# A change to a kernel

A Trainium2 kernel in raw Bass. Each change is traced through the code before it is run; then its result is given, and at the end why.

## The inputs

The reference program's inputs, by name, type and shape:

~~~text
x: float32 [64, 64, 512]
cond_2048: float32 [64, 512]
L0_cond_W_emb: float32 [512, 1024]
L0_cond_b_emb: float32 [1024]
L0_cond_g_norm: float32 [512]
L0_cond_W_qkv: float32 [512, 1536]
L0_cond_g_q: float32 [32]
L0_cond_g_k: float32 [32]
L0_cond_W_out: float32 [512, 512]
L2_cond_W_ih: float32 [512, 1536]
L2_cond_W_hh: float32 [512, 1536]
L2_cond_b_ih: float32 [1536]
L2_cond_b_hh: float32 [1536]
L3_cond_coupling: float32 [512, 512]
L3_cond_bias: float32 [512]
~~~

## The kernel

This version passes the check below. Parts that the changes do not touch are left out, as marked.

~~~python
from contextlib import ExitStack
import concourse.bass as bass
from concourse import mybir
ALU = mybir.AluOpType
ACT = mybir.ActivationFunctionType
AX = mybir.AxisListType
F32 = mybir.dt.float32
F16 = mybir.dt.float16
I32 = mybir.dt.int32
WS = 64.0
PART = 128
EPS = 1e-6
# ... lines 13 to 15 left out
HEADS = 16
# ... lines 17 to 35 left out
        self.before = half - 1 if u == 0 else half
    def later(self, d, count):
        n = self.n + d
        return None if isinstance(n, int) and n >= count else n
def need(eng, sem, value):
# ... lines 41 to 47 stand in the diff
    DH = D // HEADS
    NPAIR = B // 2
    TOK = 2 * T
    assert TOK == PART and KC == 4 and B == 64 and T == 64
    with ExitStack() as ctx:
        def sb(name, shape, dt=F32, stack=ctx):
            return stack.enter_context(nc.sbuf_tensor(name, shape, dt))
        def sem(name, stack=ctx):
            return stack.enter_context(nc.semaphore(name))
        XR = sb("XR", [PART, KC, B, T])
        condT = sb("condT", [PART, KC, B])
        ident = sb("ident", [PART, PART])
        Wx = sb("Wx", [PART, 2, KC, G3], F16)
        later = dict(
            Wih=Wx, Whh=sb("Whh", [PART, 2, KC, G3], F16), Cp=sb("Cp", [PART, 2, KC, D], F16),
            seedRZ=sb("seedRZ", [PART, 2, KC, B]), seedN=sb("seedN", [PART, 2, KC, B]),
            biasF=sb("biasF", [PART, KC, B]), alphas=sb("alphas", [PART, 1]), pshift=sb("pshift", [PART, 1]))
        banks = dict(
            psA=ctx.enter_context(nc.psum_tensor("psA", [PART, 2, D], F32)), psB=ctx.enter_context(nc.psum_tensor("psB", [PART, 2, D], F32)),
            psQ=ctx.enter_context(nc.psum_tensor("psQ", [PART, 3, D], F32)), psO=ctx.enter_context(nc.psum_tensor("psO", [PART, KC, PART], F32)))
        names = ("wih_in marked seeded_rz seeded_n xs_hi xs_ready gi_done rz_done gn_done sig_done an_done bn_done nn_done d_done zd_done h_done "
                 "hs_hi hs_ready X3_done X3b_done V_done W_done Z_done PA_done Q4_done E1_done E2_done T_done B3_done E3_done S_step P_step "
                 "th_done ts_hi ts_ready sq_done w_done r_done f_done q_done qp_done Q_done P_done ob_done")
        S = {n: sem("s_" + n) for n in names.split()}
        x2_done, x2_first = sem("x2_done"), sem("x2_first")
        ts_ = sb("ts", [PART, 2, KC, B], F16)
        first4 = sb("first4", [PART, 4, KC, B])
# ... lines 75 to 85 stand in the diff
    DH = D // HEADS
    NP = B // 2
    N0, N1, N2, N3 = (Pair(NP - d, (NP - d) // 2, (NP - d) % 2) for d in (1, 2, 3, 4))
    FIRST2 = [Pair(n, 0, n) for n in range(2)]
# ... lines 90 to 93 left out
    def sb(name, shape, dt=F32):
        return ctx.enter_context(nc.sbuf_tensor(name, shape, dt))
    def sem(name):
        return sems.enter_context(nc.semaphore(name))
# ... lines 98 to 100 left out
    WT = sb("WT", [PART, KC, 2, B])
    lidx, gqk = sb("lidx", [PART, 1]), sb("gqk", [PART, 1])
    Vt = [sb(f"Vt{u}", [PART, 2, D], F16) for u in range(2)]
    vT, brz = sb("vT", [PART, 10 * KC + 2]), sb("brz", [PART, 2 * KC])
# ... lines 105 to 107 left out
    halves = front[:, 2:4, :].rearrange("p v n -> p (v n)").bitcast(F16).rearrange("p (h i s k) -> p h i s k", h=2, i=2, k=T)
    xa = front[:, 4, :].rearrange("p (c b t) -> p c b t", c=KC, b=2)
    sq = front[:, 5:7, :]
    xn = [front[:, 7 + u, :].bitcast(F16).rearrange("p (i c n) -> p i c n", i=2, c=KC) for u in range(2)]
# ... lines 112 to 122 stand in the diff
    PT = sb("PT", [PART, 2, 2, KC, PART], F16)
    oT = sb("oT", [PART, 2, KC, PART], F16)
    x1 = sb("x1", [PART, 2, 2, KC, 2, T], F16)
    rows = [sb(f"rows{u}", [PART, KC, D], F16) for u in range(2)]
    um = [sb(f"um{u}", [PART, KC, 2, T]) for u in range(2)]
    room = [sb(f"room{u}", [PART, KC * D])[:, :] for u in range(2)]
    E = [room[u][:, 0:KC * D // 2].bitcast(F16).rearrange("p (c n) -> p c n", c=KC) for u in range(2)]
    wo32, cp32 = (r.rearrange("p (c n) -> p c n", c=KC) for r in room)
    stage, split32 = ([room[v][:, (2 + k) * D:(3 + k) * D] for k in range(2)] for v in range(2))
    split = [a.bitcast(F16).rearrange("p (i n) -> p i n", i=2) for a in split32]
    x1_last = [a.rearrange("p v n -> p (v n)").bitcast(F16).rearrange("p (v i c b t) -> p v i c b t", v=2, i=2, c=KC, b=2)
# ... lines 134 to 138 left out
    condtok, igt = (front[0:B, 2 + u, :] for u in range(2))
# ... lines 140 to 143 left out
    psA, psB, psQ, psO = (banks[n] for n in ("psA", "psB", "psQ", "psO"))
    psL = [psQ[:, b, :].rearrange("p (c v t) -> p c v t", v=2, c=KC) for b in range(2)]
    psW = psQ[:, 2, 0:KC * B].rearrange("p (c b) -> p c b", c=KC)
    Elast = [room[u][:, KC * D // 2:].bitcast(F16).rearrange("p (c n) -> p c n", c=KC) for u in range(2)]
    psF0, th0 = (psA[:, n, 0:KC * B].rearrange("p (c b) -> p c b", c=KC) for n in range(2))
    psE = psQ[:, 0, :].rearrange("p (m b) -> p m b", m=2 * KC)
# ... lines 150 to 153 left out
    def last_use(eng, p):
        if p.n == N2.n:
            eng.wait_ge(rs_T, NP)
# ... lines 157 to 163 stand in the diff
        return p.n + 1 if p.n < 2 else p.n - NP + 5
    def of_b(p, b):
# ... lines 166 to 172 stand in the diff
    w1_T, emb_done = sem("w1_T"), sem("emb_done")
    wq_hi, wq_ready, w_scaled = (sem(n) for n in ("wq_hi", "wq_ready", "w_scaled"))
    wv_hi, wv_ready, mod_ready, gain_step = (sem(n) for n in ("wv_hi", "wv_ready", "mod_ready", "gain_step"))
    x_in = [sem(f"x_in{u}") for u in range(2)]
    xr_in = [sem(f"xr_in{u}") for u in range(4)]
    rows_in = [sem(f"rows_in{u}") for u in range(2)]
    um_first, us_first = sem("um_first"), sem("us_first")
    last_blank, x1_moved, last_moved = sem("last_blank"), sem("x1_moved"), sem("last_moved")
    ssx_done, ms_done, lm_done, guess_done, rs_step = (
        sem(n) for n in ("ssx_done", "ms_done", "lm_done", "guess_done", "rs_step"))
    rs_T, xr_done, xa_done, xb_done = sem("rs_T"), sem("xr_done"), sem("xa_done"), sem("xb_done")
    xn_hi, xn_ready = sem("xn_hi"), sem("xn_ready")
# ... lines 185 to 190 stand in the diff
    mix0_done, mix_done, o_hi, o_ready = sem("mix0_done"), sem("mix_done"), sem("o_hi"), sem("o_ready")
    proj_done, x1_done, x1_hi, x1_ready = sem("proj_done"), sem("x1_done"), sem("x1_hi"), sem("x1_ready")
    e_built, samp_done, um_done, us_done = (sem(n) for n in ("e_built", "samp_done", "um_done", "us_done"))
    cp_in, wo_in, wo_plus, wo_hi, wo_lo, cp_hi, cp_lo, wr_hi, wr_lo = (
        sem(n) for n in ("cp_in", "wo_in", "wo_plus", "wo_hi", "wo_lo", "cp_hi", "cp_lo", "wr_hi", "wr_lo"))
    wr_in = [sem(f"wr_in{k}") for k in range(2)]
    ph_done, pl_done, pt_in, exp_half = sem("ph_done"), sem("pl_done"), sem("pt_in"), sem("exp_half")
    wih_out = [sem(f"wih_out{u}") for u in range(2)]
    def wq_piece(k, i):
        return Wqkv[:, i, k % KC, k // KC * D:(k // KC + 1) * D]
# ... lines 201 to 210 left out
    def wr_free(eng, k):
        if k >= 3 * KC + 2:
            eng.wait_ge(wih_out[k % 2], (k - 3 * KC) // 2 * 16)
    def pairs_at(i):
        def pair(d):
            n = i + d
            return Pair(n, n // 2, n % 2) if 0 <= n < NP else None
# ... lines 218 to 222 left out
    def _(sp):
        def load_x(p):
            need(sp, rs_T, p.n - 1)
            sp.dma_start(xtok[p.u][:, :], x[bass.ds(p.n * 2, 2), :, :].rearrange("b t d -> (b t) d")).then_inc(x_in[p.u], 16)
            sp.dma_start(of_pair(p).rearrange("p c b t -> p c (b t)"), x_turned[p.n, :, :, :]).then_inc(xr_in[p.n % 4], 16)
        def load_rows(p, b):
            need(sp, e_built, p.n * 2 + b - 1)
            sp.dma_start(rows[b][:, :, :].rearrange("p c n -> p (c n)"), rows_dram[bass.ds(p.n * 2 + b, 1), :, :]
                         .rearrange("a c n -> (a c n)").partition_broadcast(PART)).then_inc(rows_in[b], 16)
        def move_x1(p):
            x1 = x1_of(p)
            if p.n == 0:
                sp.wait_ge(last_blank, 1)
            if p.n >= N2.n:
                sp.wait_ge(last_blank, p.n - N2.n + 2)
            sp.wait_ge(x1_ready, p.n + 1)
# ... lines 239 to 243 left out
            sp.dma_start(x1[PART - 1:PART, 1, :, 0:KC - 1, :, :].rearrange("p i c b t -> p i (c b t)"),
                         x1[0:1, 0, :, 1:KC, :, :].rearrange("p i c b t -> p i (c b t)")).then_inc(moved, 16)
        def load_wr(k):
            if k < 2:
                sp.wait_ge(cp_lo, KC)
                sp.wait_ge(wo_lo, KC)
            need(sp, wr_lo, k - 1)
            sp.dma_start(stage[k % 2], wr_source(k)).then_inc(wr_in[k % 2], 16)
        def turn_p(p, h):
            sp.wait_ge(pl_done, p.n * 2 + h + 1)
# ... lines 254 to 259 stand in the diff
            sp.dma_start(wih_dram[n // 3 * PART:(n // 3 + 1) * PART, :, n % 3 * D:(n % 3 + 1) * D], split[k % 2][:, :, :])\
                .then_inc(wih_out[k % 2], 16)
        def load_wih(g):
            sp.wait_ge(qkv_done, (NP - 1) * 3 + g + 1)
            if g == 0:
                for u in range(2):
                    sp.wait_ge(wih_out[u], 3 * KC // 2 * 16)
            for i in range(2):
                sp.dma_start(Wih[:, i, :, g * D:(g + 1) * D],
                             wih_dram[:, i, g * D:(g + 1) * D].rearrange("(c p) n -> p c n", p=PART)).then_inc(S_["wih_in"], 16)
        def slot(pair, i):
# ... lines 271 to 275 left out
            if i == 2:
                sp.wait_ge(rows_ready, 1)
                sp.dma_start(rows_dram.rearrange("b c n -> b (c n)"), i0h.rearrange("b c n -> b (c n)")).then_inc(rows_out, 16)
                sp.wait_ge(rows_out, 16)
            if i == NP - 1:
# ... lines 281 to 285 left out
            if i == NP - 1:
                load_wih(1)
                load_wih(2)
            if 0 <= i + 1 - WR_FROM < WR_PIECES:
# ... lines 290 to 295 stand in the diff
        for c in range(KC):
            sp.dma_start(we32[c], W_emb[c * PART:(c + 1) * PART, :]).then_inc(wemb_in[c], 16)
# ... lines 298 to 304 stand in the diff
        load_x(THIRD)
        sp.wait_ge(emb_done, 1)
        sp.dma_start(cp32, coupling_turned.rearrange("(c p) n -> p c n", p=PART)).then_inc(cp_in, 16)
        sp.dma_start(wo32, W_out.rearrange("(c p) n -> p c n", p=PART)).then_inc(wo_in, 16)
        run(sp, slot)
# ... lines 310 to 317 left out
    def _(pool):
        nc.gpsimd.memset(ident[:, :], 0.0).then_inc(consts, 1)
# ... lines 320 to 332 left out
        def low_wv(k):
            pool.wait_ge(wv_hi, k - 2 * KC + 1)
            nc.gpsimd.tensor_tensor(wq_piece(k, 1), wq32_piece(k), wq_piece(k, 0), ALU.subtract).then_inc(wv_ready, 1)
        def add_one_to_wo():
            pool.wait_ge(wo_in, 16)
            for c in range(KC):
                d = wo32[:, c, c * PART:(c + 1) * PART]
                nc.gpsimd.tensor_tensor(d, d, ident[:, :], ALU.add).then_inc(wo_plus, 1)
        def low_wo(c):
            pool.wait_ge(wo_hi, c + 1)
            nc.gpsimd.tensor_tensor(Wo[:, 1, c, :], wo32[:, c, :], Wo[:, 0, c, :], ALU.subtract).then_inc(wo_lo, 1)
# ... lines 344 to 363 left out
        def low_halves(p):
            for h in range(2):
                pool.wait_ge(ph_done, p.n * 2 + h + 1)
                nc.gpsimd.tensor_tensor(halves[:, h, 1, :, :], S[:, 8 * h:8 * h + 8, :], halves[:, h, 0, :, :], ALU.subtract).then_inc(pl_done, 1)
        def low_x1(p):
# ... lines 369 to 372 left out
            nc.gpsimd.tensor_tensor(x1[:, 0, 1, :, :, :].rearrange("p c b t -> p c (b t)"), of_pair(p).rearrange("p c b t -> p c (b t)"),
                                    x1[:, 0, 0, :, :, :].rearrange("p c b t -> p c (b t)"), ALU.subtract).then_inc(x1_ready, 1)
# ... lines 375 to 381 left out
        def low_x(p):
            pool.wait_ge(xn_hi, p.n + 1)
            nc.gpsimd.tensor_tensor(xn[p.u][:, 1, :, :], xa[:, :, :, :].rearrange("p c b t -> p c (b t)"), xn[p.u][:, 0, :, :],
                                    ALU.subtract).then_inc(xn_ready, 1)
# ... lines 386 to 415 left out
        nc.gpsimd.tensor_tensor(hs0[:, 1, :, :], condT[:, :, :], hs0[:, 0, :, :], ALU.subtract).then_inc(S_["hs_ready"], 1)
# ... lines 417 to 428 left out
        nc.gpsimd.tensor_tensor(xs0[:, 1, :], XR[:, :, :, 0].rearrange("p c b -> p (c b)"), xs0[:, 0, :], ALU.subtract)\
            .then_inc(S_["xs_ready"], 1)
        pool.wait_ge(S_["xs_hi"], 2)
        nc.gpsimd.tensor_tensor(xs1[:, 1, :], XR[:, :, :, 1].rearrange("p c b -> p (c b)"), xs1[:, 0, :], ALU.subtract)\
            .then_inc(S_["xs_ready"], 1)
        add_taps(N0, 0, FIRST_T)
        add_taps(N0, 1, FIRST_T)
    @block.scalar
    def _(act):
# ... lines 438 to 443 stand in the diff
            need(act, ms_done, p.n)
            need(act, ssq_done, (p.n - 2) * 2)
# ... lines 446 to 454 stand in the diff
                a(o, t).then_inc(qk_hi, 1)
        def high_wr(k):
            act.wait_ge(wr_in[k % 2], 16 * (k // 2 + 1))
# ... lines 458 to 478 left out
        def squares_qk(p, n):
            act.wait_ge(qkv_done, p.n * 3 + n + 1)
            need(act, ssq_done, p.n * 2 + n - 1)
            if n == 1:
                act.wait_ge(ssx_done, min(p.n + 3, NP))
            a(sq[:, n, :], psQ[:, n, :], ACT.Square).then_inc(sq_done, 1)
# ... lines 485 to 490 left out
        def high_v(p):
            act.wait_ge(qkv_done, p.n * 3 + 3)
            need(act, mix_done, p.n - 1)
            a(Vt[p.u][:, 0, :], psQ[:, 2, :]).then_inc(v_hi, 1)
        def high_halves(p, h):
            act.wait_ge(p_done, p.n * 2 + h + 1)
            need(act, pt_in, p.n * 32)
            a(halves[:, h, 0, :, :], S[:, 8 * h:8 * h + 8, :]).then_inc(ph_done, 1)
        def high_p(p, h):
            act.wait_ge(p_T, p.n - N2.n)
            need(act, mix_done, p.n)
            a(PT[:, h, 0, :, :], psA[:, h, :].rearrange("p (j n) -> p j n", n=PART)).then_inc(pt_hi, 1)
        def exps(p, lo, hi):
            act.wait_ge(mn_done, p.n + 1)
            need(act, pl_done, p.n * 2)
            for s in range(lo, hi):
                e = a(S[:, s, :], psB[:, s // 8, s % 8 * T:(s % 8 + 1) * T], ACT.Exp, scale=-1.0, bias=mn[:, s:s + 1],
                      accum_out=den[:, s:s + 1])
                if s == HEADS // 2 - 1:
                    e.then_inc(exp_half, 1)
            if hi == HEADS:
                e.then_inc(exp_done, 1)
        def exps_at_once(p):
            act.wait_ge(sub_done, short(p))
            a(S[:, :, :], S[:, :, :], ACT.Exp, scale=-1.0).then_inc(exp_done, 1)
# ... lines 516 to 527 left out
                act.wait_ge(w1_T, 1)
            a(x1[:, 0, 0, :, :, :].rearrange("p c b t -> p c (b t)"), of_pair(p).rearrange("p c b t -> p c (b t)")).then_inc(x1_hi, 1)
        def high_x(p):
            act.wait_ge(xb_done, p.n + 1)
# ... lines 532 to 540 stand in the diff
                squares_qk(pair(0), 1)
            if i > 0:
                if p := pair(2):
                    squares_x(p)
# ... lines 545 to 559 left out
            if i == 0:
                high_cp(0)
            if (p := pair(-1)) and p.n > 1:
                exps(p, 0, 2)
# ... lines 564 to 575 stand in the diff
            if i == 1:
                high_cp(2)
            if 0 <= i - WR_FROM < WR_PIECES:
                high_wr(i - WR_FROM)
            if p := pair(-1):
                if p.n < 2:
                    high_halves(p, 0)
                high_halves(p, 1)
        act.wait_ge(condT_in, 16)
# ... lines 585 to 600 left out
        high_wv(2 * KC)
        high_wv(2 * KC + 1)
        high_wq(2 * KC + 2)
# ... lines 604 to 618 stand in the diff
        act.wait_ge(sc_done, NP)
        a(hs0[:, 0, :, :], condT[:, :, :]).then_inc(S_["hs_hi"], 1)
        high_p(N1, 0)
        high_p(N1, 1)
        exps_at_once(N0)
# ... lines 624 to 637 left out
    @block.vector
    def _(dve):
        v = nc.vector
# ... lines 641 to 653 stand in the diff
            need(dve, xn_ready, p.n)
            v.tensor_tensor(xa[:, :, :, :].rearrange("p c b t -> p c (b t)"), of_pair(p).rearrange("p c b t -> p c (b t)"),
                            rsT.unsqueeze(1).broadcast_to([PART, KC, PART]), ALU.mult).then_inc(xr_done, 1)
        def build(p, b):
            dve.wait_ge(rows_in[b], p.n * 16 + 16)
            if p.n < NP - 1:
                need(dve, samp_done, p.n * 2 + b - 1)
            elif b == 1:
# ... lines 662 to 669 left out
        def means(cols, qk, x):
            if x:
                dve.wait_ge(ssx_done, x.n + 1)
            if qk:
                dve.wait_ge(ssq_done, qk.n * 2 + 2)
            v.tensor_scalar(ms[:, cols], ss[:, cols], 1.0 / DH, EPS * WS * WS, ALU.mult, ALU.add).then_inc(ms_done, 1)
        def newton(k, cols):
            m, r, t = ms[:, cols], rs[:, cols], rt[:, cols]
            dve.wait_ge(guess_done, k + 1)
            v.tensor_tensor(t, r, r, ALU.mult).then_inc(rs_step, 1)
            dve.wait_ge(rs_step, k * STEPS + 1)
            v.scalar_tensor_tensor(out=t, in0=t, scalar=-0.5, in1=m, op0=ALU.mult, op1=ALU.mult).then_inc(rs_step, 1)
            dve.wait_ge(rs_step, k * STEPS + 2)
            v.scalar_tensor_tensor(out=r, in0=t, scalar=1.5, in1=r, op0=ALU.add, op1=ALU.mult).then_inc(rs_step, 1)
        def sums_qk(p, n):
            dve.wait_ge(sq_done, p.n * 2 + n + 1)
            v.tensor_reduce(ss[:, n * HEADS:(n + 1) * HEADS], sq[:, n, :].rearrange("p (h d) -> p h d", d=DH), AX.X, ALU.add)\
# ... lines 687 to 697 stand in the diff
        def low_p(p, h):
            dve.wait_ge(pt_hi, (p.n - N1.n) * 2 + h + 1)
            lo = v.tensor_tensor(PT[:, h, 1, :, :], psA[:, h, :].rearrange("p (j n) -> p j n", n=PART),
                                 PT[:, h, 0, :, :], ALU.subtract)
            if h == 1:
                lo.then_inc(pt_ready, 1)
        def least(p):
            dve.wait_ge(sc_done, p.n + 1)
            v.tensor_reduce(mn[:, :], psB[:, :, :].rearrange("p h (s k) -> p (h s) k", k=T), AX.X, ALU.min).then_inc(mn_done, 1)
        def subtract_least(p):
# ... lines 708 to 712 left out
            v.tensor_tensor(S[:, :, :], psB[:, :, :].rearrange("p h (s k) -> p (h s) k", k=T),
                            mn[:, :].unsqueeze(2).broadcast_to([PART, HEADS, T]), ALU.subtract).then_inc(sub_done, 1)
# ... lines 715 to 739 left out
        def low_o(p):
            dve.wait_ge(o_hi, p.n + 1)
            v.tensor_tensor(oT[:, 1, :, :], psO[:, :, :], oT[:, 0, :, :], ALU.subtract).then_inc(o_ready, 1)
        def residual(p):
            dve.wait_ge(proj_done, p.n + 1)
            r = of_pair(p).rearrange("p c b t -> p c (b t)")
            v.scalar_tensor_tensor(out=r, in0=psO[:, :, :], scalar=1.0 / (WS * WS), in1=r,
                                   op0=ALU.mult, op1=ALU.add).then_inc(x1_done, 1)
        def low_wq(k):
            dve.wait_ge(wq_hi, k + 1 if k < 2 * KC else k - 1)
            v.scalar_tensor_tensor(out=wq_piece(k, 1), in0=wq32_piece(k), scalar=WS, in1=wq_piece(k, 0),
                                   op0=ALU.mult, op1=ALU.subtract).then_inc(wq_ready, 1)
        def low_we(c):
            dve.wait_ge(we_hi, c + 1)
            v.scalar_tensor_tensor(out=We[1][:, c, :], in0=we32[c], scalar=WS, in1=We[0][:, c, :],
                                   op0=ALU.mult, op1=ALU.subtract).then_inc(we_lo, 1)
        def low_cp(c):
            dve.wait_ge(cp_hi, c + 1)
            v.scalar_tensor_tensor(out=Cp[:, 1, c, :], in0=cp32[:, c, :], scalar=WS, in1=Cp[:, 0, c, :],
                                   op0=ALU.mult, op1=ALU.subtract).then_inc(cp_lo, 1)
        def low_wr(k):
            dve.wait_ge(wr_hi, k + 1)
            wr_free(dve, k)
# ... lines 763 to 769 stand in the diff
            dve.wait_ge(grid_step, 2)
            v.tensor_scalar(ix, ix, float(D - 1), None, ALU.min).then_inc(grid_step, 1)
        def grid_middle():
# ... lines 773 to 776 left out
        def grid_back():
# ... lines 778 to 780 left out
            v.tensor_tensor(i0, ir, igt, ALU.subtract).then_inc(grid_step, 1)
        def grid_rows():
            dve.wait_ge(grid_step, 7)
            v.tensor_scalar(i0, i0, float(D - 2), None, ALU.min).then_inc(grid_step, 1)
            dve.wait_ge(grid_step, 8)
            for c in range(KC):
                last = v.tensor_scalar(i0h[:, c, :], i0, 1.0, float(-c * PART), ALU.mult, ALU.add)
            last.then_inc(rows_ready, 1)
        def grid_weight():
            v.tensor_tensor(w1, ix, i0, ALU.subtract).then_inc(w1_ready, 1)
        def weights_of_taps():
            dve.wait_ge(w1_T, 1)
            v.tensor_copy(WT[:, :, 1, :], psW)
            v.tensor_scalar(WT[:, :, 0, :], psW, -1.0, 1.0, ALU.mult, ALU.add).then_inc(wt_done, 1)
        def modulation():
# ... lines 796 to 799 left out
            v.scalar_tensor_tensor(out=modA[:, :, :], in0=psE[:, 0:KC, :], scalar=1.0 / WS, in1=along(bemb[:, 0:KC]),
                                   op0=ALU.mult, op1=ALU.add).then_inc(gain_step, 1)
            v.scalar_tensor_tensor(out=modB[:, :, :], in0=psE[:, KC:2 * KC, :], scalar=1.0 / WS, in1=along(bemb[:, KC:2 * KC]),
                                   op0=ALU.mult, op1=ALU.add).then_inc(mod_ready, 1)
            dve.wait_ge(gain_step, 2)
            v.scalar_tensor_tensor(out=modA[:, :, :], in0=modA[:, :, :], scalar=1.0, in1=along(gnorm[:, :]),
                                   op0=ALU.add, op1=ALU.mult).then_inc(mod_ready, 1)
        def modulate_first(p):
            dve.wait_ge(xr_done, 1)
            for mod, op, done in ((modA, ALU.mult, xa_done), (modB, ALU.add, xb_done)):
# ... lines 810 to 813 left out
                    dve.wait_ge(xa_done, 1)
        def low_x_first(p):
            dve.wait_ge(xn_hi, 1)
# ... lines 817 to 825 stand in the diff
            v.tensor_tensor(brz[:, :], bihT[:, 0:2 * KC], bhhT[:, 0:2 * KC], ALU.add).then_inc(gain_step, 1)
            v.tensor_scalar(seedN[:, 0, :, :], along(bhhT[:, 2 * KC:3 * KC], KC), WS, None, ALU.mult)
            v.tensor_scalar(seedN[:, 1, :, :], along(bihT[:, 2 * KC:3 * KC], KC), WS, None, ALU.mult)
            v.tensor_scalar(biasF[:, :, :], along(biasT[:, :], KC), 1.0, None, ALU.mult)
            dve.wait_ge(gain_step, 3)
            v.tensor_scalar(seedRZ[:, :, :, :].rearrange("p g c b -> p (g c) b"), along(brz[:, :], 2 * KC), WS, None, ALU.mult)
        def slot(pair, i):
            x, qk, tap = pair(2), pair(0), pair(-3)
            cols = QK_X if x else QK
            if p := pair(1):
# ... lines 836 to 844 stand in the diff
                grid_back()
            if i == 2:
                grid_rows()
            sums_qk(qk, 0)
# ... lines 849 to 859 left out
            means(cols, qk, x)
# ... lines 861 to 865 left out
            scale_qk(qk)
            if i == 0:
                low_cp(0)
            if (p := pair(-1)) and p.n > 1:
# ... lines 870 to 875 stand in the diff
                    invert_sum(p, 0)
                invert_sum(p, 1)
            if p := pair(-2):
                residual(p)
            low_v(qk)
# ... lines 881 to 891 left out
        v.tensor_tensor(cond16[:, 1, :, :], condT[:, :, :], cond16[:, 0, :, :], ALU.subtract).then_inc(cond_lo, 1)
# ... lines 893 to 911 left out
        for k in range(KC + 1, 2 * KC):
            low_wq(k)
        for k in range(2 * KC + 2, 3 * KC):
# ... lines 915 to 922 stand in the diff
        sums_qk(N0, 1)
        means(QK, N0, None)
        newton(NP + 1, QK)
        scale_qk(N0)
# ... lines 927 to 934 stand in the diff
        residual(N2)
        low_v(N0)
        least(N0)
# ... lines 938 to 962 left out
        v.tensor_tensor(ts_[:, 1, :, :], th0, ts_[:, 0, :, :], ALU.subtract).then_inc(S_["ts_ready"], 1)
        weigh_last_taps(0)
        weigh_last_taps(1)
    @block.tensor
    def _(pe):
        mm = nc.tensor.matmul
# ... lines 969 to 978 stand in the diff
                pe.wait_ge(xn_ready, p.n + 1)
            if n == 0:
                need(pe, qn_done, p.n * 2 - 1)
                need(pe, um_done, p.n * 2 - 7)
            elif n == 1:
                need(pe, qn_done, p.n * 2)
# ... lines 985 to 989 left out
            for c in range(KC):
                if p.n == 0 and n == 2 and c < 2:
                    pe.wait_ge(wv_ready, c + 1)
                elif p.n == 0:
                    pe.wait_ge(wq_ready, n * KC + c + 1 - (2 if n == 2 else 0))
                for t, (i, j) in enumerate(TERMS):
                    last = mm(psQ[:, n, :], xn[p.u][:, i, c, :], Wqkv[:, j, c, n * D:(n + 1) * D],
                              start=(c == 0 and t == 0), stop=(c == KC - 1 and t == 2))
# ... lines 998 to 1004 stand in the diff
                last = nc.tensor.transpose(psA[:, j // 4, j % 4 * PART:(j % 4 + 1) * PART],
# ... lines 1006 to 1012 stand in the diff
            for c in range(4):
                for b in range(2):
                    for t, (i, j) in enumerate(TERMS):
# ... lines 1016 to 1022 stand in the diff
            pe.wait_ge(e_built, p.n * 2 + b + 1)
            if p.n in (N2.n, N0.n):
                pe.wait_ge(last_moved, 48 if p.n == N2.n else 96)
            else:
                pe.wait_ge(x1_moved, min(p.n + 1, N2.n + 1) * 48)
            late = p.later(3, NP)
            need(pe, qn_done, NP * 2 if late is None else late * 2 + b + 1)
            need(pe, um_done, p.n * 2 + b - 1)
            o = psL[b]
            for m in range(KC):
                for c in range(KC):
                    for i in range(2):
                        last = mm(o[:, m, :, :], E_of(p, b)[:, c, m * PART:(m + 1) * PART], x1_of(p)[:, :, i, c, b, :],
                                  start=(c == 0 and i == 0), stop=(c == KC - 1 and i == 1))
            last.then_inc(samp_done, 1)
        def sample_last(b, tap):
            if tap:
                pe.wait_ge(last_moved, 96)
            else:
                pe.wait_ge(x1_ready, NP)
                pe.wait_ge(e_built, N0.n * 2 + b + 1)
                pe.wait_ge(um_done, N0.n * 2 + b - 1)
            for m in range(KC):
                for c in range(KC):
                    for i in range(2):
                        last = mm(psL[b][:, m, tap, :], E_of(N0, b)[:, c, m * PART:(m + 1) * PART], x1_of(N0)[:, tap, i, c, b, :],
                                  start=(c == 0 and i == 0), stop=(c == KC - 1 and i == 1))
            if tap:
                last.then_inc(samp_done, 1)
        def mix(p, b):
# ... lines 1053 to 1061 left out
            rows_ = slice(b * T, (b + 1) * T)
            for c in range(KC):
                for t, (i, k) in enumerate(TERMS):
                    for r in range(4):
                        h = 4 * c + r
                        last = mm(psO[r * DH:(r + 1) * DH, c, b * T:(b + 1) * T],
                                  Vt[p.u][rows_, i, h * DH:(h + 1) * DH],
                                  PT[rows_, r // 2, k, c, (r % 2) * T:(r % 2 + 1) * T], start=(t == 0), stop=(t == 2))
            last.then_inc(mix_done if b else mix0_done, 1)
        def proj(p):
# ... lines 1072 to 1074 left out
            for m in range(KC):
                for c in range(KC):
                    for t, (i, j) in enumerate(TERMS):
                        last = mm(psO[:, m, :], Wo[:, i, c, m * PART:(m + 1) * PART], oT[:, j, c, :],
                                  start=(c == 0 and t == 0), stop=(c == KC - 1 and t == 2))
            last.then_inc(proj_done, 1)
        def turn_rs(p):
# ... lines 1082 to 1084 left out
            nc.tensor.transpose(rsT, rs[:, X].broadcast_to([PART, PART]), ident[:, :]).then_inc(rs_T, 1)
        def embed(c):
            for term in TERMS[0:2], TERMS[2:3]:
                pe.wait_ge(we_lo if term[0][0] else we_hi, c + 1)
                for m in range(2 * KC):
                    for i, j in term:
                        last = mm(psE[:, m, :], We[i][:, c, m * PART:(m + 1) * PART], cond16[:, j, c, :],
                                  start=(c == 0 and m == 0 and (i, j) == (0, 0)), stop=(c == KC - 1 and i == 1), skip_group_check=True)
            return last
        def turn_w1():
            pe.wait_ge(w1_ready, 1)
            pe.wait_ge(v_ready, 3)
            for c in range(KC):
                last = nc.tensor.transpose(psW[:, c, :], w1[:, c * PART:(c + 1) * PART], ident[0:B, 0:B])
            last.then_inc(w1_T, 1)
        def cell_from_condition(part):
# ... lines 1101 to 1105 left out
            for g in range(part * KC, (part + 1) * KC):
                o = psRZ[:, part, g % KC, :] if part < 2 else psN[:, 0, g % KC, :]
                for c in range(KC):
                    for i, j in TERMS:
                        last = mm(o, Whh[:, i, c, g * PART:(g + 1) * PART], hs0[:, j, c, :], start=False, stop=False, skip_group_check=True)
            if part == 2:
                last.then_inc(S_["gn_done"], 1)
        def oscillators_from_condition():
            for i, j in TERMS:
                pe.wait_ge(S_["ts_ready"] if j else S_["ts_hi"], 1)
                for c in range(KC):
                    for m in range(KC):
                        last = mm(psF0[:, m, :], Cp[:, i, c, m * PART:(m + 1) * PART], ts_[:, j, c, :],
# ... lines 1119 to 1126 stand in the diff
            if p := pair(-1):
                scores(p)
            if i == 3:
# ... lines 1130 to 1143 left out
        for c in range(KC):
            last = embed(c)
        last.then_inc(emb_done, 1)
        pe.wait_ge(consts, 2)
# ... lines 1148 to 1154 stand in the diff
        project(N0, 2)
        mix(N2, 0)
        mix(N2, 1)
        turn_qk(N0)
# ... lines 1159 to 1185 left out
def recurrences(nc, sems, ctx, block, banks, S, x2_done, x2_first, ts_, first4, XR, condT, later, out):
    B, T = condT.shape[2], out.shape[0]
    KC = condT.shape[1]
    D = KC * PART
    G3 = 3 * D
    GC = G3 // PART
    def sb(name, shape, dt=F32):
        return ctx.enter_context(nc.sbuf_tensor(name, shape, dt))
    def sem(name):
        return sems.enter_context(nc.semaphore(name))
# ... lines 1196 to 1198 left out
    def two(name, shape, dt=F32):
# ... lines 1200 to 1214 left out
    psRZ, psN, psF, psT, psQ, psH, psE = (bank(*k) for k in (("psB", 0), ("psB", 1), ("psA", 0), ("psA", 1), ("psQ", 0), ("psQ", 1), ("psQ", 2)))
    psS = banks["psO"][:, :, :].rearrange("p c n -> p (c n)").rearrange("p (v c b) -> p v c b", v=2, c=KC)
    th, sq = psT[:, 0, :, :], psQ[:, 0, :, :]
# ... lines 1218 to 1220 left out
    out_sent = [sem(f"out_sent{u}") for u in range(2)]
# ... lines 1222 to 1235 left out
    def _(pe):
        mm = nc.tensor.matmul
        TERMS = ((0, 0), (0, 1), (1, 0))
        def gate_products(W_, src, part, gates):
            for g in gates:
                o = psRZ[:, g // KC, g % KC, :] if g < 2 * KC else psN[:, part, g - 2 * KC, :]
                for c in range(KC):
                    for i, j in TERMS:
                        last = mm(o, W_[:, i, c, g * PART:(g + 1) * PART], src[:, j, c, :], start=False, stop=False, skip_group_check=True)
# ... lines 1245 to 1261 left out
        def stage(t, s):
# ... lines 1263 to 1269 left out
            for c in range(KC):
                for m in range(KC):
                    last = mm(psF[:, s % 2, m, :], Cp[:, 0, c, m * PART:(m + 1) * PART], ts_[:, 1, c, :],
# ... lines 1273 to 1329 left out
        def a(out, in_, f=ACT.Copy, **k):
            return nc.scalar.activation(out, in_, f, **k)
# ... lines 1332 to 1425 left out
    def _(dve):
# ... lines 1427 to 1597 left out
        def last(t):
# ... lines 1599 to 1652 left out
    def _(pool):
        def tt(out, in0, in1, op=ALU.add):
            return nc.gpsimd.tensor_tensor(flat(out), flat(in0), flat(in1), op)
        def low_xs(n):
            pool.wait_ge(S["xs_hi"], n + 1)
            nc.gpsimd.tensor_tensor(xs[:, 1, :, :].rearrange("p c b -> p (c b)"), xr(n), xs[:, 0, :, :].rearrange("p c b -> p (c b)"),
                            ALU.subtract).then_inc(S["xs_ready"], 1)
        def low_h(n, src):
            pool.wait_ge(S["hs_hi"], n + 1)
            tt(hs[:, 1, :, :], src, hs[:, 0, :, :], ALU.subtract).then_inc(S["hs_ready"], 1)
# ... lines 1663 to 1671 left out
        def part_z(n):
# ... lines 1673 to 1675 left out
            tt(en, rz[:, 1, :, :], dn, ALU.mult).then_inc(S["zd_done"], 1)
        def less_p(n):
# ... lines 1678 to 1680 left out
            tt(V, X3b, P, ALU.subtract).then_inc(S["V_done"], 1)
# ... lines 1682 to 1716 left out
    def _(sp):
        def step(t):
            sp.wait_ge(S["ob_done"], t.n + 1)
            rows = LAST_HALF if t.n == T - 1 else PART
            sp.dma_start(out[t.n, 0:rows, :], flat(ob[t.u][0:rows, :, :])).then_inc(out_sent[t.u], 16)
        run(sp, lambda: None, step)
        sp.wait_ge(out_sent[0], T // 2 * 16)
        sp.wait_ge(out_sent[1], (T // 2 + 1) * 16)
def kernel(**inputs):
# ... lines 1726 to 1729 left out
    x, cond = inputs["x"], inputs["cond_2048"]
    B, T, D = x.shape
    KC = D // PART
    vectors = [inputs[n].reshape(-1, PART) for n in ("L0_cond_b_emb", "L0_cond_g_norm", "L2_cond_b_ih", "L2_cond_b_hh", "L3_cond_bias")]
    vectors += [np.tile(inputs[n], PART // inputs[n].shape[0]).reshape(1, PART) for n in ("L0_cond_g_q", "L0_cond_g_k")]
    laid_out = dict(
        x=x,
        x_turned=x.reshape(B // 2, 2, T, KC, PART).transpose(0, 4, 3, 1, 2).reshape(B // 2, PART, KC, 2 * T),
# ... lines 1738 to 1743 stand in the diff
    for name, a in laid_out.items():
        a = np.ascontiguousarray(a)
        arrays[f"in_{name}"] = a
        args.append(nc.dram_tensor(f"in_{name}", a.shape, mybir.dt.from_np(a.dtype), kind="ExternalInput").ap())
    out = nc.dram_tensor("out", (T, PART, KC * B), F32, kind="ExternalOutput").ap()
    rows = nc.dram_tensor("rows_dram", (B, KC, D), F16, kind="Internal").ap()
    wih = nc.dram_tensor("wih_dram", (D, 2, 3 * D), F16, kind="Internal").ap()
    program(nc, *args, out, rows, wih)
    r = run_bass_kernel_spmd(nc, [arrays], core_ids=[0])
    return r.results[0]["out"].reshape(T, PART, KC, B).transpose(3, 0, 2, 1).reshape(B, T, D)
~~~

## The check

Each version is built for the chip and then run in the instruction-level simulator with its race detector on. The run must end, and the outputs must be finite and agree with the reference within bounds. A version can fail by a data race, a semaphore race, a deadlock, NaN or inf, wrong values, a read of memory that it has not written, or a refusal by the build. The simulator fills memory that was never written with NaN and refuses most reads of bytes that still belong to an earlier tile. The race detector takes semaphore waits and drains, with what follows from them, as order. Queue order serves between TensorE's matmuls and transposes, except in the row-tile case below; on another engine it does not order a compute instruction's write after an earlier compute instruction's read, whatever the distance. It also counts as data races, when nothing orders them, two engines on one PSUM bank and 32-partition quadrant, reads included; two matmuls from different row tiles of one tiling mode into one bank and quadrant; and two Pool instructions in which different Q7 cores both read or both write the same 16 partitions, the cores being counted from each operand's start partition. A wait on an engine's compute instruction covers its earlier compute instructions. Most reads of SBUF or PSUM bytes last written under another tensor's name are refused, padding included.

## Change 1, to the kernel above

~~~diff
--- before.py
+++ after.py
@@ -41,7 +41,7 @@
     if isinstance(value, int) and value <= 0:
         return
     eng.wait_ge(sem, value)
-def program(nc, x, x_turned, cond, cond_turned, vectors, W_emb, W_qkv, W_out, W_ih, W_hh, coupling_turned, out, rows_dram, wih_dram):
+def program(nc, x, x_turned, cond, cond_turned, vectors, gains, W_emb, W_qkv, W_out, W_ih, W_hh, coupling_turned, out, rows_dram, wih_dram):
     B, T, D = x.shape
     KC = D // PART
     G3 = W_ih.shape[1]
@@ -75,11 +75,11 @@
         block = ctx.enter_context(nc.Block())
         with ExitStack() as s:
             attention_and_sampling(nc, ctx, s, block, banks, S, x2_done, x2_first, ts_, first4, XR, condT, ident, Wx, later, x, x_turned, cond, cond_turned,
-                                   vectors, W_emb, W_qkv, W_out, W_ih, W_hh, coupling_turned, rows_dram, wih_dram)
+                                   vectors, gains, W_emb, W_qkv, W_out, W_ih, W_hh, coupling_turned, rows_dram, wih_dram)
         with ExitStack() as s:
             recurrences(nc, ctx, s, block, banks, S, x2_done, x2_first, ts_, first4, XR, condT, later, out)
 def attention_and_sampling(nc, sems, ctx, block, banks, S_, x2_done, x2_first, ts_, first4, XR, condT, ident, Wx, later, x, x_turned, cond, cond_turned,
-                           vectors, W_emb, W_qkv, W_out, W_ih, W_hh, coupling_turned, rows_dram, wih_dram):
+                           vectors, gains, W_emb, W_qkv, W_out, W_ih, W_hh, coupling_turned, rows_dram, wih_dram):
     B, T, D = x.shape
     KC = D // PART
     G3 = W_ih.shape[1]
@@ -112,11 +112,14 @@
     QK, X, QK_X = slice(0, 2 * HEADS), slice(2 * HEADS, 2 * HEADS + 1), slice(0, 2 * HEADS + 1)
     ss, ms, lm, rs, rt = (sb(n, [PART, 2 * HEADS + 1]) for n in ("ss", "ms", "lm", "rs", "rt"))
     qn = sb("qn", [PART, 2, D])
-    qkT = first4[:, :, :, :].rearrange("p a c b -> p (a c b)").bitcast(F16).rearrange("p (i v c n) -> p i v c n", i=2, v=2, c=KC)
+    qkh = qn[:, :, :].rearrange("p v n -> p (v n)").bitcast(F16).rearrange("p (v i n) -> p v i n", v=2, i=2)
+    gain_row = sb("gain_row", [PART, D])
+    qkT = first4[:, :, :, :].rearrange("p a c b -> p (a c b)").bitcast(F16).rearrange("p (v i c n) -> p v i c n", i=2, v=2, c=KC)
     hs0 = first4[:, 0, :, :].rearrange("p c b -> p (c b)").bitcast(F16).rearrange("p (i c b) -> p i c b", i=2, c=KC)
     xs0, xs1 = (first4[:, k, :, :].rearrange("p c b -> p (c b)").bitcast(F16).rearrange("p (i n) -> p i n", i=2) for k in (1, 3))
     Q0 = first4[:, 2, :, :]
     S = sb("S", [PART, HEADS, T])
+    gains2 = S[:, :, :].rearrange("p s k -> p (s k)").rearrange("p (v n) -> p v n", v=2)
     mn = sb("mn", [PART, HEADS])
     den = sb("den", [PART, HEADS])
     rden = sb("rden", [PART, HEADS])
@@ -157,7 +160,7 @@
         elif p.n == N1.n:
             eng.wait_ge(qkv_done, NP * 3)
         else:
-            eng.wait_ge(qk_T, NP)
+            eng.wait_ge(qk_in, 32 * (NP - 1))
     def E_of(p, b):
         return Elast[b] if p.n == NP - 1 else E[b]
     def short(p):
@@ -166,7 +169,7 @@
         return XR[:, :, p.n * 2 + b, :]
     def of_pair(p):
         return XR[:, :, p.n * 2:p.n * 2 + 2, :]
-    cond_in, condT_in, vectors_in = sem("cond_in"), sem("condT_in"), sem("vectors_in")
+    condT_in, vectors_in = sem("condT_in"), sem("vectors_in")
     wemb_in, wqkv_in = [sem(f"wemb_in{c}") for c in range(KC)], [sem(f"wqkv_in{k}") for k in range(2 * KC)]
     cond_hi, cond_lo, we_hi, we_lo, wt_done = (sem(n) for n in ("cond_hi", "cond_lo", "we_hi", "we_lo", "wt_done"))
     consts, grid_step, rows_ready, rows_out, w1_ready = (sem(n) for n in ("consts", "grid_step", "rows_ready", "rows_out", "w1_ready"))
@@ -185,6 +188,7 @@
     qkv_done, sq_done, ssq_done, qn_done = sem("qkv_done"), sem("sq_done"), sem("ssq_done"), sem("qn_done")
     v_hi, v_ready = sem("v_hi"), sem("v_ready")
     qk_T, qk_hi, qk_ready = sem("qk_T"), sem("qk_hi"), sem("qk_ready")
+    q_gained, qk_low, qk_in = sem("q_gained"), sem("qk_low"), sem("qk_in")
     sc_done, mn_done, sub_done, exp_done, den_done, rden_done, p_done = (
         sem(n) for n in ("sc_done", "mn_done", "sub_done", "exp_done", "den_done", "rden_done", "p_done"))
     p_T, pt_hi, pt_ready = sem("p_T"), sem("pt_hi"), sem("pt_ready")
@@ -254,6 +258,11 @@
             need(sp, mix_done, p.n)
             sp.dma_start_transpose(PT[:, h, :, :, :].rearrange("p i j n -> p (i j) n"), halves[:, h, :, :, :].rearrange("p i s k -> p (i s k)"))\
                 .then_inc(pt_in, 16)
+        def turn_qk(p, n):
+            sp.wait_ge(qk_low, p.n * 2 + n + 1)
+            need(sp, sc_done, p.n)
+            sp.dma_start_transpose(qkT[:, n, :, :, :].rearrange("p i c n -> p (i c) n"), qkh[:, n, :, :].rearrange("p i n -> p (i n)"))\
+                .then_inc(qk_in, 16)
         def store_wih(k):
             sp.wait_ge(wr_lo, k + 1)
             n = k - 3 * KC
@@ -290,6 +299,8 @@
                 load_wr(i + 1 - WR_FROM)
             if 3 * KC <= i - 1 - WR_FROM < WR_PIECES:
                 store_wih(i - 1 - WR_FROM)
+            turn_qk(pair(0), 0)
+            turn_qk(pair(0), 1)
             if p := pair(-2):
                 load_rows(p, 1)
         sp.dma_start(condT[:, :, :], cond_turned).then_inc(condT_in, 16)
@@ -298,7 +309,6 @@
         for k in range(3 * KC):
             if k == 0:
                 load_x(FIRST2[0])
-                sp.dma_start(condtok, cond).then_inc(cond_in, 16)
             if k == KC:
                 load_x(FIRST2[1])
             sp.dma_start(wq32_piece(k), W_qkv[k % KC * PART:(k % KC + 1) * PART, k // KC * D:(k // KC + 1) * D]).then_inc(wq_sem(k), 16)
@@ -438,6 +448,8 @@
         def a(out, in_, f=ACT.Copy, **k):
             return nc.scalar.activation(out, in_, f, **k)
         act.dma_start(vT[:, :], vectors).then_inc(vectors_in, 16)
+        act.dma_start(gains2.rearrange("p v n -> p (v n)"), gains.rearrange("v n -> (v n)").partition_broadcast(PART)).then_inc(vectors_in, 16)
+        act.dma_start(condtok, cond).then_inc(vectors_in, 16)
         nc.scalar.add_instruction(mybir.InstLoadActFuncSet(name=nc.get_next_instruction_name(), act_func_set_id=LN_EXP_SET))
         def squares_x(p):
             act.wait_ge(x_in[p.u], p.half * 16 + 16)
@@ -446,9 +458,13 @@
             need(act, ssx_done, p.n)
             a(sq[:, 1, :], xtok[p.u][:, :], ACT.Square, scale=X_SCALE, accum_out=ss[:, X]).then_inc(ssx_done, 1)
         def high_qk(p, n):
-            act.wait_ge(qk_T, p.n + 1)
+            act.wait_ge(qn_done if n else q_gained, p.n * 2 + 2 if n else p.n + 1)
+            need(act, qk_in, p.n * 32)
+            a(qkh[:, n, 0, :], psA[:, n, :]).then_inc(qk_hi, 1)
+        def high_qk_turned(p, n):
+            act.wait_ge(qk_T, 1)
             need(act, sc_done, p.n)
-            o, t = qkT[:, 0, n, :, :], psA[:, n, :].rearrange("p (c n) -> p c n", c=KC)
+            o, t = qkT[:, n, 0, :, :], psA[:, n, :].rearrange("p (c n) -> p c n", c=KC)
             if n == 0:
                 a(o, t, scale=gqk[:, 0:1]).then_inc(qk_hi, 1)
             else:
@@ -532,9 +548,6 @@
             need(act, qkv_done, (p.n - 1) * 3)
             a(xn[p.u][:, 0, :, :], xa[:, :, :, :].rearrange("p c b t -> p c (b t)")).then_inc(xn_hi, 1)
         def slot(pair, i):
-            if p := pair(-1):
-                high_qk(p, 0)
-                high_qk(p, 1)
             if i == 0:
                 squares_qk(pair(0), 0)
                 squares_x(THIRD)
@@ -564,12 +577,16 @@
             if p := pair(-2):
                 high_o(p)
             guess(i + 2, QK_X if pair(2) else QK)
-            if p := pair(-1):
-                if p.n > 1:
-                    exps(p, 2, HEADS)
-                    high_halves(p, 0)
-                else:
-                    exps_at_once(p)
+            p = pair(-1)
+            if p and p.n > 1:
+                exps(p, 2, HEADS // 2)
+            high_qk(pair(0), 0)
+            high_qk(pair(0), 1)
+            if p and p.n > 1:
+                exps(p, HEADS // 2, HEADS)
+                high_halves(p, 0)
+            elif p:
+                exps_at_once(p)
             if i == 1:
                 high_wo(2)
             high_v(pair(0))
@@ -604,15 +621,13 @@
         high_wq(2 * KC + 3)
         for i in range(NP - 1):
             slot(*pairs_at(i))
-        high_qk(N1, 0)
-        high_qk(N1, 1)
         squares_qk(N0, 0)
         high_x1(N3)
         squares_qk(N0, 1)
         guess(NP + 1, QK)
         high_o(N2)
-        high_qk(N0, 0)
-        high_qk(N0, 1)
+        high_qk_turned(N0, 0)
+        high_qk_turned(N0, 1)
         high_v(N0)
         exps_at_once(N1)
         high_x1(N2)
@@ -641,13 +656,16 @@
         STEPS = 3
         def low_qk(p, n):
             dve.wait_ge(qk_hi, p.n * 2 + n + 1)
+            v.tensor_tensor(qkh[:, n, 1, :], psA[:, n, :], qkh[:, n, 0, :], ALU.subtract).then_inc(qk_low, 1)
+        def low_qk_turned(p, n):
+            dve.wait_ge(qk_hi, p.n * 2 + n + 1)
             need(dve, sc_done, p.n)
             t = psA[:, n, :].rearrange("p (c n) -> p c n", c=KC)
             if n == 0:
-                v.scalar_tensor_tensor(out=qkT[:, 1, 0, :, :], in0=t, scalar=gqk[:, 0:1],
+                v.scalar_tensor_tensor(out=qkT[:, 0, 1, :, :], in0=t, scalar=gqk[:, 0:1],
                                        in1=qkT[:, 0, 0, :, :], op0=ALU.mult, op1=ALU.subtract)
             else:
-                v.tensor_tensor(qkT[:, 1, 1, :, :], t, qkT[:, 0, 1, :, :], ALU.subtract).then_inc(qk_ready, 1)
+                v.tensor_tensor(qkT[:, 1, 1, :, :], t, qkT[:, 1, 0, :, :], ALU.subtract).then_inc(qk_ready, 1)
         def scale_x(p):
             dve.wait_ge(rs_T, p.n + 1)
             dve.wait_ge(xr_in[p.n % 4], p.n // 4 * 16 + 16)
@@ -687,11 +705,14 @@
                 .then_inc(ssq_done, 1)
         def scale_qk(p):
             dve.wait_ge(rs_step, (p.n + 3) * STEPS)
-            need(dve, qk_T, p.n)
+            to = sq if p.n == NP - 1 else psA
             for n in range(2):
-                v.tensor_tensor(qn[:, n, :].rearrange("p (h d) -> p h d", d=DH), psQ[:, n, :].rearrange("p (h d) -> p h d", d=DH),
+                v.tensor_tensor(to[:, n, :].rearrange("p (h d) -> p h d", d=DH), psQ[:, n, :].rearrange("p (h d) -> p h d", d=DH),
                                 rs[:, n * HEADS:(n + 1) * HEADS].unsqueeze(2).broadcast_to([PART, HEADS, DH]), ALU.mult)\
                     .then_inc(qn_done, 1)
+                if n == 0 and p.n < NP - 1:
+                    dve.wait_ge(qn_done, p.n * 2 + 1)
+                    v.tensor_tensor(psA[:, 0, :], psA[:, 0, :], gain_row[:, :], ALU.mult).then_inc(q_gained, 1)
         def low_v(p):
             dve.wait_ge(v_hi, p.n + 1)
             v.tensor_tensor(Vt[p.u][:, 1, :], psQ[:, 2, :], Vt[p.u][:, 0, :], ALU.subtract).then_inc(v_ready, 1)
@@ -763,7 +784,7 @@
             v.scalar_tensor_tensor(out=wr_piece(k, 1), in0=stage[k % 2], scalar=WS, in1=wr_piece(k, 0),
                                    op0=ALU.mult, op1=ALU.subtract).then_inc(wr_lo, 1)
         def grid_front():
-            dve.wait_ge(cond_in, 16)
+            dve.wait_ge(vectors_in, 48)
             v.tensor_scalar(ix, condtok, 1.0, 0.5, ALU.add, ALU.mult).then_inc(grid_step, 1)
             dve.wait_ge(grid_step, 1)
             v.tensor_scalar(ix, ix, float(D - 1), 0.0, ALU.mult, ALU.max).then_inc(grid_step, 1)
@@ -817,9 +838,11 @@
             v.tensor_tensor(xn[p.u][:, 1, :, :], xa[:, :, :, :].rearrange("p c b t -> p c (b t)"), xn[p.u][:, 0, :, :],
                             ALU.subtract).then_inc(xn_ready, 1)
         def gains():
-            dve.wait_ge(vectors_in, 16)
+            dve.wait_ge(vectors_in, 48)
             v.tensor_scalar(gnorm[:, :], gnorm[:, :], WS, None, ALU.mult).then_inc(gain_step, 1)
             v.tensor_scalar(gqk[:, :], gq[:, 0:1], gq[:, 1:2], -float(DH) ** -0.5, ALU.mult, ALU.mult)
+            v.scalar_tensor_tensor(out=gain_row[:, :], in0=gains2[:, 0, :], scalar=-float(DH) ** -0.5, in1=gains2[:, 1, :],
+                                   op0=ALU.mult, op1=ALU.mult)
         def seeds():
             def along(vector, n):
                 return vector.unsqueeze(2).broadcast_to([PART, n, B])
@@ -836,9 +859,6 @@
                 scale_x(p)
             if i == 1:
                 grid_middle()
-            if p := pair(-1):
-                low_qk(p, 0)
-                low_qk(p, 1)
             if tap:
                 build(tap, 0)
             if i == 1:
@@ -870,6 +890,8 @@
                 invert_sum(p, 0)
             if tap:
                 build(tap, 1)
+            low_qk(qk, 0)
+            low_qk(qk, 1)
             if p := pair(-1):
                 if p.n < 2:
                     sum_p(p)
@@ -915,8 +937,6 @@
             low_wq(k)
         for i in range(NP - 1):
             slot(*pairs_at(i))
-        low_qk(N1, 0)
-        low_qk(N1, 1)
         build(N3, 0)
         sums_qk(N0, 0)
         least(N1)
@@ -927,8 +947,8 @@
         build(N3, 1)
         low_o(N2)
         subtract_least(N1)
-        low_qk(N0, 0)
-        low_qk(N0, 1)
+        low_qk_turned(N0, 0)
+        low_qk_turned(N0, 1)
         sum_p(N1)
         invert_sum(N1, 0)
         invert_sum(N1, 1)
@@ -969,10 +989,10 @@
         TERMS = ((0, 0), (0, 1), (1, 0))
         def turn_qk(p):
             pe.wait_ge(qn_done, p.n * 2 + 2)
-            need(pe, qk_ready, p.n)
+            pe.wait_ge(qk_low, p.n * 2)
             for n in range(2):
                 for c in range(KC):
-                    last = nc.tensor.transpose(psA[:, n, c * PART:(c + 1) * PART], qn[:, n, c * PART:(c + 1) * PART], ident[:, :])
+                    last = nc.tensor.transpose(psA[:, n, c * PART:(c + 1) * PART], sq[:, n, c * PART:(c + 1) * PART], ident[:, :])
             last.then_inc(qk_T, 1)
         def project(p, n):
             if n == 0:
@@ -998,7 +1018,7 @@
             last.then_inc(qkv_done, 1)
         def turn_p(p):
             pe.wait_ge(p_done, p.n * 2 + 2)
-            need(pe, qk_ready, NP)
+            pe.wait_ge(qk_ready, 1)
             if p.n == N0.n:
                 pe.wait_ge(pt_ready, 1)
             for j in range(HEADS // 2):
@@ -1006,7 +1026,10 @@
                                            S[:, 2 * j:2 * j + 2, :].rearrange("p h k -> p (h k)"), ident[:, :])
             last.then_inc(p_T, 1)
         def scores(p):
-            pe.wait_ge(qk_ready, p.n + 1)
+            if p.n == NP - 1:
+                pe.wait_ge(qk_ready, 1)
+            else:
+                pe.wait_ge(qk_in, 32 * (p.n + 1))
             late = min(p.n + 3, NP)
             pe.wait_ge(xr_done, late)
             need(pe, exp_done, p.n)
@@ -1016,7 +1039,7 @@
                         for r in range(4):
                             rows_ = slice(r * DH, (r + 1) * DH)
                             last = mm(psB[(r % 2) * T:(r % 2 + 1) * T, r // 2, (c * 2 + b) * T:(c * 2 + b + 1) * T],
-                                      qkT[rows_, i, 0, c, b * T:(b + 1) * T], qkT[rows_, j, 1, c, b * T:(b + 1) * T],
+                                      qkT[rows_, 0, i, c, b * T:(b + 1) * T], qkT[rows_, 1, j, c, b * T:(b + 1) * T],
                                       start=(t == 0), stop=(t == 2))
             last.then_inc(sc_done, 1)
         def sample(p, b):
@@ -1119,8 +1142,6 @@
                                   start=(c == 0 and m == 0 and (i, j) == (0, 0)), stop=(c == KC - 1 and i == 1), skip_group_check=True)
             last.then_inc(S_["f_done"], 1)
         def slot(pair, i):
-            if p := pair(-1):
-                turn_qk(p)
             project(pair(0), 0)
             if i == 0:
                 turn_rs(FIRST2[1])
@@ -1148,7 +1169,6 @@
         turn_rs(FIRST2[0])
         for i in range(NP - 1):
             slot(*pairs_at(i))
-        turn_qk(N1)
         project(N0, 0)
         scores(N1)
         project(N0, 1)
@@ -1738,6 +1758,7 @@
         cond=cond,
         cond_turned=cond.T.reshape(KC, PART, B).transpose(1, 0, 2),
         vectors=np.concatenate(vectors, axis=0).T,
+        gains=np.stack([np.tile(inputs[n], D // inputs[n].shape[0]) for n in ("L0_cond_g_q", "L0_cond_g_k")]),
         W_emb=inputs["L0_cond_W_emb"], W_qkv=inputs["L0_cond_W_qkv"], W_out=inputs["L0_cond_W_out"],
         W_ih=inputs["L2_cond_W_ih"], W_hh=inputs["L2_cond_W_hh"], coupling_turned=inputs["L3_cond_coupling"].T)
     arrays, args = {}, []
~~~

### Trace

1. The diff, in its order.
 - Signatures and `laid_out`: a new DRAM input `gains`, [2, D].
 - Buffers: `qkh` is an F16 view of `qn`; `gain_row` is new (2 KiB per partition); `qkT` is re-laid as (v i c n); `gains2` is a view of `S`.
 - `last_use`: the third branch now waits `qk_in`.
 - Semaphores: `cond_in` goes; `q_gained`, `qk_low`, `qk_in` are added.
 - SP: a new `turn_qk` (DMA transpose), called in `slot`; the `condtok` load leaves SP.
 - ACT: two loads added on `vectors_in`; `high_qk` now copies psA to `qkh`; `high_qk_turned` is kept for N0; `exps` is split at head 8.
 - DVE: `low_qk` and `low_qk_turned`; `scale_qk` writes psA, or `sq` for N0; `gains` fills `gain_row`.
 - PE: `turn_qk` only for N0; `scores` waits `qk_in`, except for N0.

2. Loads. Three ACT-issued DMAs raise `vectors_in` by 16 each, and both printed waiters, `gains` and `grid_front`, ask for 48, which only all three complete. Whether an unprinted line waits for 16 cannot be seen. `gains` names both a parameter and a DVE-local function; ACT's DMA resolves to the parameter, since the function is local to the DVE body. Closed for the printed lines.

3. `gains2` sits in `S`. Can `S` be overwritten before `gain_row` has been computed? The first printed overwrite is `subtract_least(0)`, which depends on scores(0). That waits `qk_in` 32, hence `qk_low` 2, an increment by a later DVE instruction than `gains`. A wait on an engine's compute instruction covers its earlier compute instructions, so this closes. The homes of the early weight staging pieces are left out. The read of `gain_row` follows the `rs_step` wait, also on later DVE instructions.

4. `scale_qk(p)`, p < NP-1. `v.tensor_tensor(to[:, n, :]...)` reads psQ and an SBUF broadcast, so only one input is in PSUM, as the Trainium skill's PSUM page requires, and the output is fp32. The in-place gain multiply waits `qn_done` 2p+1 and has one PSUM input too. Overwriting psA after pair p-1: `low_qk(p-1)` waited `qk_hi`, so ACT's reads are over, and the `rs_step` wait of (p+3)*3 covers `low_qk(p-1)`, an earlier DVE instruction. ACT reads bank 0 after `q_gained` p+1, while DVE writes bank 1; ACT reads bank 1 after `qn_done` 2p+2. `low_qk(p, n)` reads bank n after ACT's copy of n. No bank conflict.

5. `qkh` and its transposes. `high_qk` waits `qk_in` 32p, so both transposes of p-1 are complete, and later transposes cannot be issued before `qk_low` of pair p: the count is unambiguous. `turn_qk` waits `qk_low` 2p+n+1, which carries `qk_hi` with it, and `sc_done` p, so `qkT` is free. The source is [128, 1024] F16 and the destination [128, 8, 128], the shape of `turn_p`. Both transposes go out on SP, one descriptor stream, so the Trainium skill's warning in DMA: Bandwidth & Descriptors about two transposing streams is not met. Value check: column c*128+q lands on partition q of chunk c, as `scores` expects; `gain_row` tiles the DH gains over D.

6. Order in a middle slot, p = 10. ACT runs guess(12), heads 2..7 of pair 9 (giving `exp_half`), `high_qk(10)`, then heads 8..15. DVE runs newton, `scale_qk(10)`, `invert_sum(9, 0)`, `build(7, 1)`, `low_qk(10)`, and only then `invert_sum(9, 1)`. For pairs 0 and 1, `sum_p` follows `low_qk`, and `exps_at_once` follows `high_qk`. The printed waits form no cycle here. The rows for build(7, 1) are requested by SP in slot 9, after `turn_qk(9)`, which needs nothing from slot 10. Closed.

7. N0 on the compute engines. `scale_qk(N0)` writes `sq` after the sums have read it (the `rs_step` wait covers them). PE `turn_qk(N0)` waits `qn_done` 64 and `qk_low` 2*(NP-1) = 62, taking NP = B // 2 = 32. The 62 is met: DVE calls `low_qk(qk, 0)` and `low_qk(qk, 1)` in `for i in range(NP - 1)`, 31 slots with two increments each. `low_qk_turned(N0)` increments only `qk_ready`, and `qk_T` and `qk_ready` reach 1, as their waiters ask. Thus 62 is the final value of `qk_low`.

8. SP's last trips. Does SP also stop its calls of `turn_qk` before N0? In `slot` the lines
 `turn_qk(pair(0), 0)` and `turn_qk(pair(0), 1)` stand at body level with no condition. SP does not use `range(NP - 1)`; it calls `run(sp, slot)`, whose body is left out. Its slot does hold `if i == NP - 1:` with `load_wih(1)` and `load_wih(2)`. `load_wih` waits `qkv_done` (NP-1)*3+g+1, the projections of N0, and these are the loads that fill `Wih`. So the slot is meant to run at i = NP-1 = 31. From that second `if i == NP - 1:` to the new calls every line is printed, and none returns.

9. At i = 31, `pair(0)` is `Pair(31, 15, 1)`. `turn_qk` executes `sp.wait_ge(qk_low, p.n * 2 + n + 1)`, that is 31*2+0+1 = 63. By step 7 the semaphore stops at 62. Could another instruction raise it? `qk_low` is new in this diff, so its only increment is the printed one in `low_qk`, and the removed tail calls `low_qk(N1, ...)` were replaced by the in-loop calls already counted. N0's queries and keys take the PE path, so no 63rd increment exists. SP stalls for ever.

10. What stands behind the stall? The second transpose of slot 31 (needing 64), then `load_rows(p, 1)` for N2 in that slot, and everything later on SP. `build(N2, 1)` needs those rows through `rows_in[1]`, so DVE stops as well, and the sampling of the last pairs with it. The run cannot end even if the other engines were otherwise free.

11. A side question: if `run` goes past NP-1, `pair(0)` is None from i = 32, and `p.n` would raise while the program is being traced. The range of `run` is left out, so this cannot be settled. The wait at i = 31 is unsatisfiable either way.

12. `last_use` for N0 waits `qk_in` 32*31 = 992, which the 62 transposes of pairs 0..30 reach. It fits a buffer that was `qn`; the list behind `x1_last` is left out. No fault found there.

13. Weighing. The data accesses of the new path are ordered by `q_gained`, `qk_hi`, `qk_low`, `qk_in` and `sc_done`, and no race was found among printed lines. The deciding fault is SP's unguarded `turn_qk(pair(0), ...)` in the last slot: it asks for 63 from a semaphore that ends at 62, on every schedule. The forecast is a hang; a trace-time refusal is the lesser possibility, resting on the unseen `run`.

Verdict before the run: it deadlocks (chance of passing: 6 in 100).

### Result

The version deadlocked.

~~~text
DeadlockException: Deadlock detected!
simulate(): machine quiescent with 17 timeline(s) still parked — deadlock:
  core 0 I-1672: parked on SemWait { wait: SyncWait { sync_type: semaphore, id: 231, ant_name: Some("x1_hi"), wait_mode: sem_ge_imm, wait_value: Some(31), wait_reg: None }, receive_overhead_ns: 35 }
  core 0 I-17179: parked on SemWait { wait: SyncWait { sync_type: semaphore, id: 191, ant_name: Some("last_moved"), wait_mode: sem_ge_imm, wait_value: Some(48), wait_reg: None }, receive_overhead_ns: 12 }
  core 0 I-3763: parked on SemWait { wait: SyncWait { sync_type: semaphore, id: 230, ant_name: Some("x1_done"), wait_mode: sem_ge_imm, wait_value: Some(31), wait_reg: None }, receive_overhead_ns: 4 }
[cut]
~~~

## Trying a fix

Step 9 found it: SP waits for `qk_low` 63, which ends at 62. The cut message fits: `last_moved` 48 is PE's wait in `sample(N2, b)`, and `x1_hi` 31 and `x1_done` 31 likely wait behind DVE's stop at `build(N2, 1)`. A repair must skip SP's transposes of N0.

~~~diff
--- before.py
+++ after.py
@@ -300,6 +300,7 @@
             if 3 * KC <= i - 1 - WR_FROM < WR_PIECES:
                 store_wih(i - 1 - WR_FROM)
-            turn_qk(pair(0), 0)
-            turn_qk(pair(0), 1)
+            if i < NP - 1:
+                turn_qk(pair(0), 0)
+                turn_qk(pair(0), 1)
             if p := pair(-2):
                 load_rows(p, 1)
~~~

SP now issues 62 transposes, so `qk_in` ends at 992, the value that `scores(N1)` and `last_use` for N0 ask for, and no SP wait asks for more than `qk_low` 62. N0 keeps its PE path. The guard adds no access or space. What remains is a fault that the hang hid, such as a left-out waiter in the tail, a race on a reused buffer, or precision in the pre-gained queries; a pass is more likely. Chance of passing: 80 in 100.

The patched version passed the check.

The patched version passed, so with SP's two transposes of N0 left out every wait is met in the simulator; it was not run on a chip. The run also answers the forecast's worries about a left-out waiter, a race on a reused buffer and precision, for this check. The patch cures the fault and gives up nothing: N0's queries and keys were always meant to be turned by PE.

## Why change 1 failed

The rule is arithmetic from the code: a wait for more than the highest value that a semaphore reaches never ends. A chip would hang too: the Trainium skill's "Debugging Trainium Hangs" lists unsatisfiable semaphore waits as a cause (not run).

Before the change SP had no part in this turning. PE turned all 32 pairs, N1 and N0 through calls after its loop, and the other engines made matching calls, so the counts met.

The trace in hindsight. Steps 7 to 9 decided it and hold: 31 * 2 = 62 increments against 31 * 2 + 0 + 1 = 63. Step 12's 62 * 16 = 992 also holds.

Step 10 followed the stall through `load_rows` and `build(N2, 1)`. The printed message shows PE waiting for `last_moved` 48, a semaphore that the step did not name; SP's `move_x1` appears to raise it, so it would fall under the step's "everything later on SP", but the line that chooses the semaphore and the calls of `move_x1` are left out. The printed part shows neither SP's own wait for `qk_low` nor the DVE's wait; the first rests on the count and on the patch that passed.

Step 11's doubt is settled: the failing version was built and reached the simulator, so `pair(0)` was not None there. Step 8 inferred from the `NP - 1` branch that SP's slot runs at i = 31; the pass with only that trip's calls removed bears it out. Step 3 relied on the place of the call of `gains`, which is left out.

To carry over. When a change moves work to a new path but keeps the last trip on the old one, compare the trip counts of the engines that increment and wait on the new semaphore, and check that the waiter's last trip is excluded too.
